# Scheduling of the accumulating DMAs that add the two expert-output ranks into `out_s` on the Pool queue

A Trainium2 kernel in raw Bass, reviewed for correctness before it was run.

## The reference

~~~python
import numpy as np
import jax
import jax.numpy as jnp
def _softmax(x, axis=-1):
    return jax.nn.softmax(x, axis=axis)
def _gelu(x):
    return jax.nn.gelu(x, approximate=True)
def _silu(x):
    return jax.nn.silu(x)
def _sigmoid(x):
    return jax.nn.sigmoid(x)
def _layernorm(x, axis=-1, eps=1e-05):
    m = jnp.mean(x, axis=axis, keepdims=True)
    v = jnp.var(x, axis=axis, keepdims=True)
    return (x - m) / jnp.sqrt(v + eps)
def _scatter_add(tgt, idx, src, axis=0):
    return tgt.at[idx].add(src)
def _segment_sum(src, seg, n):
    return jax.ops.segment_sum(src, seg, n)
kernel_name = 'mk_adj_ffn_d1_adj_r2_a5049e'
def setup_inputs(seed: int=0):
    np.random.seed(seed)
    _w = jnp.asarray
    def _rec_inputs():
        import jax
        import jax.numpy as jnp
        _gk = jax.random.key(seed)
        x = -8.776e-05 + 1 * jax.random.normal(jax.random.fold_in(_gk, 1), (10000, 128), jnp.float32)
        _a = jax.random.bernoulli(jax.random.fold_in(_gk, 2), 0.0008, (10000, 10000))
        _a = jnp.logical_or(_a, jnp.swapaxes(_a, -1, -2))
        _a = jnp.logical_or(_a, jnp.eye(10000, dtype=bool))
        _af = _a.astype(jnp.float32)
        _af = _af * jax.random.uniform(jax.random.fold_in(_gk, 3), (10000, 10000), jnp.float32, 0.05, 1)
        adj = _af
        return (x, adj)
    x, adj = _rec_inputs()
    def _L0_gnn_setup():
        import jax, jax.numpy as jnp
        import numpy as np
        N_USER = 10000
        N_ITEM = 10000
        HID = 128
        key = jax.random.key(seed)
        k1, k2, k3, k4, k5, k6, k7 = jax.random.split(key, 7)
        scale = 1.0 / np.sqrt(HID)
        return {'user_feat': jax.random.normal(k1, (N_USER, HID), dtype=jnp.float32), 'item_feat': jax.random.normal(k2, (N_ITEM, HID), dtype=jnp.float32), 'adj': jax.random.uniform(k3, (N_USER, N_ITEM), dtype=jnp.float32), 'W_item': jax.random.uniform(k4, (HID, HID), dtype=jnp.float32, minval=-scale, maxval=scale), 'b_item': jax.random.uniform(k5, (HID,), dtype=jnp.float32, minval=-scale, maxval=scale), 'W_user': jax.random.uniform(k6, (HID, HID), dtype=jnp.float32, minval=-scale, maxval=scale), 'b_user': jax.random.uniform(k7, (HID,), dtype=jnp.float32, minval=-scale, maxval=scale)}
    _L0_gnn_all = _L0_gnn_setup()
    _L0_gnn_in = {k: v for k, v in _L0_gnn_all.items() if k in ('item_feat', 'W_item', 'b_item', 'W_user', 'b_user')}
    del _L0_gnn_all
    def _L0_ffn_setup():
        import jax, jax.numpy as jnp
        import numpy as np
        B, T, D, H, E = (16, 2048, 128, 256, 8)
        key = jax.random.key(seed)
        ks = jax.random.split(key, 5)
        x = jax.random.normal(ks[0], (B, T, D), dtype=jnp.float32)
        gate_w = jax.random.normal(ks[1], (D, E), dtype=jnp.float32) * 0.02
        gate_b = jnp.zeros((E,), dtype=jnp.float32)
        W1 = jax.random.normal(ks[2], (E, D, H), dtype=jnp.float32) * 0.02
        b1 = jnp.zeros((E, H), dtype=jnp.float32)
        W2 = jax.random.normal(ks[3], (E, H, D), dtype=jnp.float32) * 0.02
        b2 = jnp.zeros((E, D), dtype=jnp.float32)
        return {'x': x, 'gate_w': gate_w, 'gate_b': gate_b, 'W1': W1, 'b1': b1, 'W2': W2, 'b2': b2}
    _L0_ffn_all = _L0_ffn_setup()
    _L0_ffn_in = {k: v for k, v in _L0_ffn_all.items() if k in ('gate_w', 'gate_b', 'W1', 'b1', 'W2', 'b2')}
    del _L0_ffn_all
    return {'x': x, 'adj': adj, 'L0_gnn_item_feat': _L0_gnn_in['item_feat'], 'L0_gnn_W_item': _L0_gnn_in['W_item'], 'L0_gnn_b_item': _L0_gnn_in['b_item'], 'L0_gnn_W_user': _L0_gnn_in['W_user'], 'L0_gnn_b_user': _L0_gnn_in['b_user'], 'L0_ffn_gate_w': _L0_ffn_in['gate_w'], 'L0_ffn_gate_b': _L0_ffn_in['gate_b'], 'L0_ffn_W1': _L0_ffn_in['W1'], 'L0_ffn_b1': _L0_ffn_in['b1'], 'L0_ffn_W2': _L0_ffn_in['W2'], 'L0_ffn_b2': _L0_ffn_in['b2']}
def reference(x, adj, L0_gnn_item_feat, L0_gnn_W_item, L0_gnn_b_item, L0_gnn_W_user, L0_gnn_b_user, L0_ffn_gate_w, L0_ffn_gate_b, L0_ffn_W1, L0_ffn_b1, L0_ffn_W2, L0_ffn_b2):
    import jax
    import jax.numpy as jnp
    def _L0_gnn_ref(user_feat, item_feat, adj, W_item, b_item, W_user, b_user):
        import jax, jax.numpy as jnp
        import numpy as np
        N_USER = 10000
        N_ITEM = 10000
        HID = 128
        h = item_feat @ W_item.T + b_item
        b = user_feat @ W_user.T + b_user
        return jax.nn.relu(adj @ h + b)
    def _L0_ffn_ref(x, gate_w, gate_b, W1, b1, W2, b2):
        import jax, jax.numpy as jnp
        import numpy as np
        B, T, D, H, E = (16, 2048, 128, 256, 8)
        Bb, Tt, Dd = x.shape
        Ee = gate_w.shape[1]
        xf = x.reshape(-1, Dd)
        N = xf.shape[0]
        logits = xf @ gate_w + gate_b
        probs = jax.nn.softmax(logits, axis=-1)
        top2_vals, top2_idx = jax.lax.top_k(probs, 2)
        cw = jnp.zeros((N, Ee), dtype=xf.dtype).at[jnp.arange(N)[:, None], top2_idx].add(top2_vals)
        def step(acc, params):
            w1, bb1, w2, bb2, we = params
            h = jax.nn.gelu(xf @ w1 + bb1, approximate=False)
            y = h @ w2 + bb2
            return (acc + we[:, None] * y, None)
        out, _ = jax.lax.scan(step, jnp.zeros_like(xf), (W1, b1, W2, b2, cw.T))
        return out.reshape(Bb, Tt, Dd)
    x = x + _L0_gnn_ref(_layernorm(x, axis=-1), L0_gnn_item_feat, adj, L0_gnn_W_item, L0_gnn_b_item, L0_gnn_W_user, L0_gnn_b_user)
    x = x + _L0_ffn_ref(_layernorm(x, axis=-1)[None], L0_ffn_gate_w, L0_ffn_gate_b, L0_ffn_W1, L0_ffn_b1, L0_ffn_W2, L0_ffn_b2)[0]
    return x
_drawn_inputs = setup_inputs
def setup_inputs(seed=0):
    import zlib
    import numpy as np
    out = dict(_drawn_inputs(seed))
    spreads = {'L0_ffn_gate_b': (0.0, 0.72), 'L0_ffn_b1': (0.0, 0.8), 'L0_ffn_b2': (0.0, 0.535)}
    factors = {'L0_ffn_gate_w': 4.074, 'L0_ffn_W1': 8.0, 'L0_ffn_W2': 8.0}
    for name, (base, spread) in spreads.items():
        noise = np.random.default_rng([zlib.crc32(name.encode()), seed]).standard_normal(out[name].shape)
        drawn = base * np.exp(spread * noise) if base else spread * noise
        out[name] = jnp.asarray(drawn.astype(out[name].dtype))
    for name, factor in factors.items():
        out[name] = (out[name] * factor).astype(out[name].dtype)
    return out
~~~

## The kernel before

This version passed the check below.

Parts that the change does not touch are left out, as marked.

~~~python
import concourse.bass as bass
from concourse import mybir
from concourse.alu_op_type import AluOpType as ALU
from contextlib import ExitStack
F32 = mybir.dt.float32
F32R = mybir.dt.float32r
I32 = mybir.dt.int32
U32 = mybir.dt.uint32
ACT = mybir.ActivationFunctionType
AX = mybir.AxisListType
P = 128
N_USER, N_ITEM, D, HID, E = 10000, 10000, 128, 256, 8
BLOCKS = 20
UB = N_USER // BLOCKS
SUBS = 4
TS = UB // SUBS
KT = N_ITEM // P
TAIL = N_ITEM - KT * P
KC = 3
CH = KT // KC
NCH = BLOCKS * CH
RAW, HIS, LOS = 6, 3, 2
TAILP = 96
EPS = 1e-5
FEAT = 2
FW = FEAT * KC * P
S = 17
GROUPS = [(0, 12), (12, S)]
T = 512
def most_tiles(blocks):
    return (2 * blocks * UB - E) // T + E
NTG = [most_tiles(hi - lo) for lo, hi in GROUPS]
NT = sum(NTG)
CAP = [((hi - lo) * UB + T + SUBS - 1) // SUBS * SUBS for lo, hi in GROUPS]
ROW0 = [0, E * CAP[0] + T]
SPARE0 = [ROW0[g] + E * CAP[g] for g in range(2)]
ZROWS = SPARE0[1] + T
ZDUMP = P - TS
W = 132
RANK = S * T
PAIRS = 6
DUMP = 2 * RANK
ND = (BLOCKS - S) * E
NTHR = max(hi - lo for lo, hi in GROUPS) * UB // T + 1
CWR = 32
# ... lines 46 to 48 left out
TABLE_AT = (17, 18, 19)
XT_LOAD, X1S_STORE, TAIL_LOAD, XTOK_LOAD = 8, 10, 20, 25
LAG = 2
GS = 19
RS = 6
BIAS = 6
XR = 8
FILL_AT = [(hi + 1) * CH + 4 for lo, hi in GROUPS]
FIRST_W1 = [at + E // 2 + 1 for at in FILL_AT]
STEP = [(FIRST_W1[1] - FIRST_W1[0]) / NTG[0], (NCH - 2 - FIRST_W1[1]) / NTG[1]]
W1_AT = [FIRST_W1[g] + int(STEP[g] * i) for g in range(2) for i in range(NTG[g])]
NI = NT + ND
W1_AT += [NCH + d for d in range(ND)]
W2_AT = [w + 3 for w in W1_AT]
YT_AT = [w + 2 for w in W2_AT[:NT]]
ZT_AT = [w - 3 for w in W1_AT[:NT]]
SPLIT_AT = [w - (1 if o < NT else 2) for o, w in enumerate(W1_AT)]
W_LOAD = [0, 0] + [w + 5 for w in W1_AT[:NT - 2]] + [NCH - 3, NCH - 2]
ZT_LOAD = [0, 0] + [max(W1_AT[k - 2] + 5, FILL_AT[k >= NTG[0]] + E // 2) for k in range(2, NT)]
LAST = NCH + ND + 5
def lag(n):
    return min(n + LAG, max(n, NCH))
GELU_AT, EVAC_AT, YOUT_AT, ZR_AT = ([lag(n) for n in at] for at in (W1_AT[:NT], W2_AT[:NT], YT_AT, ZT_AT))
# ... lines 72 to 77 left out
def build(nc, adj, adj_tail, x_tok, x_t, feat_t, feat_tail, wi_t, bb, bsel_d, wu_t, gate_w, gate_b,
          w12, b12, b2, ident_d, tri_d, w8_d, base_d, dest_d, sel_d, ints_d, idx_d, out_s, out_d, zs, rr):
    ctx = ExitStack()
    with ctx:
        def sb(name, shape, dt=F32):
            return ctx.enter_context(nc.sbuf_tensor("s_" + name, shape, dt))
        def sem(name):
            return ctx.enter_context(nc.semaphore(name))
# ... lines 86 to 130 left out
        b2p = sb("b2p", [CWR, D], F32R)
        ints = sb("ints", [1, NTHR + NTG[0] + E * E])
        fill = early[:, :].rearrange("p (s w) -> p s w", w=W)
        bn = sb("bn", [P, 2 * SUBS, 6])
# ... lines 135 to 147 left out
        nt_t = sb("nt_t", [1, 3, E])
        tbl = sb("tbl", [1, 4, NTG[0]])
        tab = sb("tab", [1, 2, NT], I32)
        fillat = sb("fillat", [1, 2, E], I32)
        big = gt[0:1, :, :].rearrange("p a n -> p (a n)")[:, 0:NTG[0] * E]
        lg, zz, ez, pr, kk, pr2, slot, msk = (gt[:, i, :].rearrange("p (s e) -> p s e", e=E) for i in range(8))
        def bank(name):
            return ctx.enter_context(nc.psum_tensor("p_" + name, [P, 512], F32))
# ... lines 156 to 197 left out
        NL = 13
# ... lines 199 to 233 left out
        def _(sp):
# ... lines 235 to 273 left out
            def load_zt(k):
# ... lines 275 to 277 left out
                if k == 0:
                    sp.wait_ge(filled, 16 * E)
                    sp.wait_ge(spare_filled, 16 * 2)
                if k == NTG[0]:
                    sp.wait_ge(filled, 2 * 16 * E)
                r = sp.value_load(tab[0:1, 0, k:k + 1], min_val=0, max_val=ZROWS - T)
# ... lines 284 to 366 left out
            sp.wait_ge(stored, 16 * (BLOCKS - S))
            sp.wait_ge(rank0_added, 16 * (PAIRS + 1))
            sp.wait_ge(rank1_added, 16 * (PAIRS + 1))
        @block.tensor
        def _(pe):
# ... lines 372 to 811 left out
        def _(dve):
# ... lines 813 to 960 left out
            NG = NTG[0]
            thr, iota, low = ints[:, 0:NTHR], ints[:, NTHR:NTHR + NG], ints[:, NTHR + NG:]
            def table(g_, part):
                first, n, t0 = sum(NTG[:g_]), NTG[g_], 13 * g_
                row0 = base0[0:1, g_ * E:(g_ + 1) * E]
                if part == 0:
# ... lines 967 to 1038 left out
                v = dg(d).rearrange("p (h n) -> p h n", h=2)
                tt(v, v, dwbc(d)[:, 0:UB].unsqueeze(1).to_broadcast([P, 2, UB]), ALU.mult).then_inc(gw_made, 1)
            def dense_rest(d):
                dve.wait_ge(gh_made, NT + d + 1)
                tt(dgl(d), dg(d), dgh(d).bitcast(F32), ALU.subtract).then_inc(gl_made, 1)
            def dense_out(q):
                dve.wait_ge(w2_done, NT + E * (q - S + 1))
                x = xt[:, q % 3, :]
                tt(x, dy(q)[:, 0:UB], x, ALU.add).then_inc(out_made, 1)
            def items(n):
                for k in range(NT):
                    if GELU_AT[k] == n:
                        g_rest(k)
                for k in range(NT):
                    if ZR_AT[k] == n:
                        ext(k)
                        z_rest(k)
                for k in range(NT):
                    if YOUT_AT[k] == n:
                        y_out(k)
                for o in range(NT + 2):
                    if SPLIT_AT[o] == n:
                        w_rest(o)
            def post(p, c):
                if c == X1_AT:
                    make_x1(p)
                if c == BN2_AT:
                    stats2(p)
                if c == LG_AT:
                    logits(p)
                if c == SOFT_AT:
                    softmax(p)
                if c == TOP1_AT:
                    top(p, 0)
                if c == TOP2_AT:
                    top(p, 1)
                    mask(p)
                if c == SLOT_AT and p < S:
                    slots(p)
            dve.wait_ge(bb_round, 1)
            tt(bbp[:, :], bbs[:, :], bbh[:, :].bitcast(F32), ALU.subtract).then_inc(bb_lo, 1)
            dve.wait_ge(bb_lo, 1)
            nc.vector.tensor_copy(bbp[0:2, :], bbh[0:2, :].bitcast(F32)).then_inc(bb_split, 1)
            h_rest(0)
            h_rest(1)
            for n in range(LAST):
                b, c = n // CH, n % CH
                if n < NCH:
                    lo_chunk(n)
                if b == 0:
                    if c + 2 < CH:
                        h_rest(c + 2)
                    if c + 2 == CH:
                        dve.wait_ge(h_hi_made, CH + 1)
                        m = h_tail[64:TAILP, :]
                        tt(m, y[0][64:TAILP, 0:D], m.bitcast(F32), ALU.subtract).then_inc(h_made, 1)
                    if c == 8:
                        dve.wait_ge(gsum_done, 1)
                        nc.vector.scalar_tensor_tensor(out=gatec[:, :], in0=small[:, 0:E], scalar=-1.0 / D,
                                                       in1=gatew[:, :], op0=ALU.mult, op1=ALU.add)\
                            .then_inc(gatec_made, 1)
                        nc.vector.tensor_copy(base[:, :], base0[:, 0:E]).then_inc(base_set, 1)
                    if c == 9:
                        dve.wait_ge(late_loaded, 16 * NL)
                        nc.vector.tensor_copy(idx[:, :], idx0[:, :])
                    if c == 16:
                        dve.wait_ge(b2_hi, 1)
                        tt(b2p[:, :], yt[0:CWR, 0:D], zh[0:CWR, 0:D].bitcast(F32), ALU.subtract).then_inc(b2_lo, 1)
                        dve.wait_ge(b2_lo, 1)
                        nc.vector.tensor_copy(b2p[0:CWR // 2, :], zh[0:CWR // 2, 0:D].bitcast(F32))\
                            .then_inc(b2_split, 1)
                if n < NCH and c == BN1_AT + (4 if b == 0 else 0):
                    stats1(b)
                if b >= 1 and n < NCH:
                    post(b - 1, c)
                if n < NCH:
                    if c == BN2_AT + (3 if b == 0 else 0):
                        variances(b)
                    if c == FIN_AT + (3 if b == 0 else 0):
                        shifts(b)
                    if c == TAILLO_AT:
                        tail_rest(b)
                for g_ in range(2):
                    for i in range(3):
                        if n == GROUPS[g_][1] * CH + TABLE_AT[i]:
                            table(g_, i)
                if n == NCH:
                    make_x1(BLOCKS - 1)
                items(n)
                d = n - NCH
                if d == -1:
                    dz_rest(S)
                if 0 <= d < ND:
                    scale(d)
                if 0 <= d - 1 < ND:
                    dense_rest(d - 1)
                if 0 <= d and d + 2 < E:
                    w_rest(NT + d + 2)
                if d >= E + 3 and (d - 3) % E == 0:
                    dense_out(S + (d - 3) // E - 1)
                if d == 1:
                    stats2(BLOCKS - 1)
                    variances(BLOCKS)
                if d == 4:
                    shifts(BLOCKS)
                if d == 3:
                    dz_rest(S + 1)
                if d == 6:
                    logits(BLOCKS - 1)
                if d == 10:
                    dz_rest(S + 2)
                    softmax(BLOCKS - 1)
                if d == 11:
                    top(BLOCKS - 1, 0)
                if d == 12:
                    top(BLOCKS - 1, 1)
                if d == 13:
                    mask(BLOCKS - 1)
        @block.gpsimd
        def _(pool):
            gp = nc.gpsimd
            def power_of_rs(j):
                lo, hi = SUBS if j == 0 else 0, SUBS if j == BLOCKS else 2 * SUBS
                pool.wait_ge(var_made, j + 1)
                if j >= 1:
                    pool.wait_ge(ln1_normed, j)
                if j >= 2:
                    pool.wait_ge(ln2_normed, j - 1)
                    pool.wait_ge(z_made, j - 1)
                gp.tensor_tensor(rs[0:TS, 1, lo:hi], rs[0:TS, 5, lo:hi], mhalf[0:TS, lo:hi], ALU.pow)\
                    .then_inc(pow_made, 1)
            def power(p):
                pool.wait_ge(z_made, p + 1)
                gp.tensor_tensor(gt[0:TS, 2, :], ebase[0:TS, :], gt[0:TS, 1, :], ALU.pow).then_inc(ez_made, 1)
            def add_rank(i, k):
                blocks = GROUPS[0][1] // PAIRS
                first, last = (i * blocks, (i + 1) * blocks) if i < PAIRS else GROUPS[1]
                if k == 0:
                    pool.wait_ge(rr_zeroed, 16 * 3)
                    pool.wait_ge(x1_stored, 16 * last)
                    for j in range(2):
                        pool.wait_ge(sent[j], 16 * SUBS * tiles_of(j, NTG[0] if i < PAIRS else NT))
                else:
                    pool.wait_ge(rank0_added, 16 * (i + 1))
                rows_of = slice(first * T, last * T), slice(k * RANK + first * T, k * RANK + last * T)
                out, new = (t[rows, :].rearrange("(p s) d -> p (s d)", p=P) for t, rows in zip((out_s, rr), rows_of))
                gp.dma_start(out, new, max_dma_last_dim=8192, accum_op=ALU.add).then_inc((rank0_added, rank1_added)[k], 16)
            def scatter(p):
                pool.wait_ge(slots_made, p + 1)
                pool.wait_ge(rows_ready, 2 * (p + 1))
                pool.wait_ge(rows_copied, p + 1)
                for k in range(2):
                    for s in range(SUBS):
                        j = k * SUBS + s
                        gp.indirect_dma_start(
                            out=zs[:, :],
                            out_offset=bass.IndirectOffsetOnAxis(ap=idx[:, j:j + 1].bitcast(U32), axis=0),
                            in_=rows[k][:, s, :], in_offset=None).then_inc(scattered, 16)
            def send(k):
                pool.wait_ge(y_made, k + 1)
                pool.wait_ge(ext_made, 2 * (k + 1))
                for s in range(SUBS):
                    gp.indirect_dma_start(
                        out=rr[:, :],
                        out_offset=bass.IndirectOffsetOnAxis(ap=dests[:, k % XR, s:s + 1].bitcast(U32), axis=0),
                        in_=yrows(k)[:, s * D:(s + 1) * D], in_offset=None).then_inc(sent[k % 2], 16)
            gp.memset(ones[:, :], 1.0).then_inc(sets, 1)
            gp.memset(mhalf[:, :], -0.5)
            gp.memset(ebase[:, :], 2.718281828459045).then_inc(sets, 1)
            gp.memset(rows[0][:, :, :], 0.0).then_inc(sets, 1)
            gp.memset(rows[1][:, :, :], 0.0).then_inc(sets, 1)
            pool.wait_ge(sets, 4)
            pool.wait_ge(late_loaded, 16 * NL)
            for i in range(2):
                gp.tensor_scalar(pads[:, i, :], dest0[:, :], float(DUMP + i * T), None, ALU.add).then_inc(spare_set, 1)
            pool.wait_ge(tri_round, 2)
            gp.memset(x1s[:, :], 0.0).then_inc(spare_set, 1)
            power_of_rs(0)
            pool.wait_ge(spare_set, 3)
            for n in range(LAST):
                b, c = n // CH, n % CH
                if 1 <= b and n < NCH:
                    p = b - 1
                    if c == BN2_AT:
                        power_of_rs(b)
                    if c == LG_AT:
                        power(p)
                    if c == SLOT_AT and p < S:
                        scatter(p)
                if n == 2 * CH:
                    pool.wait_ge(h_prod, CH + 1)
                    pool.wait_ge(gsum_done, 1)
                    pool.wait_ge(bb_split, 1)
                    gp.memset(fill, 0.0).then_inc(fill_set, 1)
                    pool.wait_ge(fill_set, 1)
                    gp.tensor_scalar(fill[:, :, D + 1], dest0[:, :], float(DUMP + 2 * T), None, ALU.add)\
                        .then_inc(fill_set, 1)
                for k in range(NT):
                    if YOUT_AT[k] == n:
                        send(k)
                        i = k - NTG[0] - 1
                        if 0 <= i < 2 * PAIRS:
                            add_rank(i % PAIRS, i // PAIRS)
            power_of_rs(BLOCKS)
            power(BLOCKS - 1)
            add_rank(PAIRS, 0)
            add_rank(PAIRS, 1)
def kernel(**inputs):
    import numpy as np
    import concourse.bacc as bacc
    from concourse.bass_utils import run_bass_kernel_spmd as run
    def f(name):
        return np.asarray(inputs[name])
    cut = KT * P
    adj = f("adj")
    a = adj[:, :cut].reshape(BLOCKS, UB, CH, KC, P).transpose(0, 2, 4, 3, 1)
    a = np.ascontiguousarray(a).reshape(BLOCKS, CH, P, KC * UB)
    at = adj[:, cut:].reshape(BLOCKS, UB, TAIL).transpose(0, 2, 1)
    tail = np.zeros((BLOCKS, TAILP, UB), np.float32)
    x = f("x")
    xtok = np.zeros((BLOCKS, P, SUBS, D), np.float32)
    xtok[:, :TS] = x.reshape(BLOCKS, SUBS, TS, D).transpose(0, 2, 1, 3)
    feat = f("L0_gnn_item_feat")
    feat_tail = np.zeros((P, TAILP), np.float32)
    bsel = np.zeros((4, P + TAILP), np.float32)
    bsel[[0, 2], :P] = 1.0
    for r in (0, 32, 64):
        tail[:, r:r + TAIL] = at
        tail[:, r + TAIL] = 1.0
        feat_tail[:, r:r + TAIL] = feat[cut:].T
        bsel[[0, 2], P + r:P + r + TAIL] = 1.0
        bsel[[1, 3], P + r + TAIL] = 1.0
    n_feat = CH // FEAT
    sel = np.zeros((2 * E, E), np.float32)
    for e in range(E):
        sel[[e, E + e], e] = 1.0
    tri = np.zeros((P, 2 * P), np.float32)
    tri[:, :P] = np.arange(P)[:, None] < np.arange(P)[None, :]
    tri[:, P:] = 1.0
    low = (np.arange(E)[None, :] <= np.arange(E)[:, None]).astype(np.float32)
    ints = np.concatenate([np.arange(NTHR) * T, np.arange(NTG[0]), low.reshape(-1)]).astype(np.float32)
    past = np.zeros((P, 2 * SUBS), np.float32)
    past[TS:] = ZROWS + np.arange(ZDUMP * 2 * SUBS).reshape(ZDUMP, -1)
    w12 = np.zeros((E, P, 2 * HID), np.float32)
    w12[:, :, :HID] = f("L0_ffn_W1")
    w12[:, :, HID:] = f("L0_ffn_W2").reshape(E, 2, P, D).transpose(0, 2, 1, 3).reshape(E, P, HID)
    bi, bu = f("L0_gnn_b_item"), f("L0_gnn_b_user")
    arrays = {
        "adj": a,
        "adj_tail": tail,
        "x_tok": xtok.reshape(BLOCKS, P, SUBS * D),
        "x_t": x.reshape(BLOCKS, UB, D).transpose(0, 2, 1),
        "feat_t": feat[:cut].reshape(n_feat, cut // n_feat, D).transpose(0, 2, 1),
        "feat_tail": feat_tail,
        "wi_t": f("L0_gnn_W_item").T,
        "bb": np.stack([bi, bu, bi, bu]),
        "bsel": bsel,
        "wu_t": f("L0_gnn_W_user").T,
        "gate_w": f("L0_ffn_gate_w"),
        "gate_b": np.tile(f("L0_ffn_gate_b"), (P, SUBS)),
        "w12": w12,
        "b12": np.concatenate([f("L0_ffn_b1").reshape(E, 2, P), f("L0_ffn_b2").reshape(E, 1, P)], 1).transpose(0, 2, 1),
        "b2": np.tile(f("L0_ffn_b2"), (CWR // E, 1)),
        "ident": np.eye(P, dtype=np.float32),
        "tri": tri,
        "w8": np.tile(np.arange(E, 0, -1).astype(np.float32), (P, 1)),
        "base": np.tile(np.concatenate([ROW0[i] + np.arange(E) * CAP[i] for i in range(2)]).astype(np.float32), (P, 1)),
        "dest": np.arange(P * SUBS).reshape(P, SUBS).astype(np.float32),
        "sel": sel,
        "ints": ints.reshape(1, -1),
        "idx": past,
    }
    arrays = {k: np.ascontiguousarray(v) for k, v in arrays.items()}
    nc = bacc.Bacc("TRN2", target_bir_lowering=False, num_devices=1, dynamic_dma_scratch_size=4096)
    args = [nc.dram_tensor(k, v.shape, F32, kind="ExternalInput").ap() for k, v in arrays.items()]
    out_s = nc.dram_tensor("out_s", (S * T, D), F32, kind="ExternalOutput").ap()
    out_d = nc.dram_tensor("out_d", (BLOCKS - S, D, UB), F32, kind="ExternalOutput").ap()
    zs = nc.dram_tensor("zs", (ZROWS + ZDUMP * 2 * SUBS, W), F32, kind="Internal").ap()
    rr = nc.dram_tensor("rr", (DUMP + 2 * T, D), F32, kind="Internal").ap()
    build(nc, *args, out_s, out_d, zs, rr)
    r = run(nc, [arrays], core_ids=[0])
    first = r.results[0]["out_s"].reshape(S, P, SUBS, D)[:, :TS].transpose(0, 2, 1, 3).reshape(S * UB, D)
    rest = r.results[0]["out_d"].transpose(0, 2, 1).reshape((BLOCKS - S) * UB, D)
    return np.ascontiguousarray(np.concatenate([first, rest]))
~~~

## The change

The routed expert rows land in `rr`, one region per rank, and must be added onto the stored `x1` rows in `out_s`. This version takes those accumulating DMAs out of the loop that sends expert tiles and issues them together once all tiles are sent and the last `power` step is done. All seven rank-0 adds go first and the seven rank-1 adds follow. Each rank-1 add still waits for its rank-0 partner, and the send loop has less to do.

~~~diff
--- before.py
+++ after.py
@@ -1235,15 +1235,13 @@
                         .then_inc(fill_set, 1)
                 for k in range(NT):
                     if YOUT_AT[k] == n:
                         send(k)
-                        i = k - NTG[0] - 1
-                        if 0 <= i < 2 * PAIRS:
-                            add_rank(i % PAIRS, i // PAIRS)
             power_of_rs(BLOCKS)
             power(BLOCKS - 1)
-            add_rank(PAIRS, 0)
-            add_rank(PAIRS, 1)
+            for k in range(2):
+                for i in range(PAIRS + 1):
+                    add_rank(i, k)
 def kernel(**inputs):
     import numpy as np
     import concourse.bacc as bacc
     from concourse.bass_utils import run_bass_kernel_spmd as run
~~~

## The check

The check is the build for the chip, then a run in the instruction-level simulator with its race detector on. The run must end, and the outputs must be finite and agree with the reference within bounds. The ways it can end:

A. it passes
B. a data race: two accesses to the same memory (SBUF, PSUM or DRAM) that nothing orders, a PSUM bank conflict among them
C. a semaphore race: a wait that different increments can meet, or an increment or clear that is not ordered with a wait and can change what the wait sees
D. deadlock or hang: instructions wait on each other for ever, whether the build finds the cycle, the simulator stops, or the run times out
E. NaN or inf turns up in an output or on the way
F. wrong values: finite, but they differ from the reference by more than the check allows
G. a read of memory that was never written or still holds another tile's data, or an access out of bounds
H. the build refuses the kernel: no space, an operand or instruction that the hardware rules do not allow, or a check of the builder such as low-precision accumulation
I. the chip stops the program with an error

## The review, before the run

**Coverage.** The old loop used `i = k - NTG[0] - 1`, with NTG = [31, 17] and NT = 48. That issued (0..5, rank 0) at k = 32..37 and (0..5, rank 1) at k = 38..43, then the `PAIRS` pair at the end. The new loops issue i = 0..6 for k = 0, then for k = 1. These are the same 14 DMAs, each issued once. SP ends on `16 * (PAIRS + 1)` = 112 for both semaphores, and seven increments of 16 give exactly that.

**Order on `out_s`.** A rank-0 add needs the `x1` store, ordered by `pool.wait_ge(x1_stored, 16 * last)`. `last` is 2, 4, .., 12 and then 17, and the threshold for 17 is 272. A rank-1 add follows its rank-0 add through `pool.wait_ge(rank0_added, 16 * (i + 1))`. Pairs cover disjoint rows: 1024 each for i < 6, and 2560 for blocks 12 to 16. Adds of different i therefore never touch the same bytes.

**Order on `rr`.** Before the rank-0 adds, Pool waits on `sent[0]` and `sent[1]`. For i < 6 the thresholds are 16·4·16 = 1024 and 16·4·15 = 960. For i = 6 they are 1536 each, which is every send. All sends are already issued, so the waits can be met. Group 1 sends still in flight write rows of blocks 12 to 16 or dump rows, never rows read by i < 6. Rank 1 has no `sent` wait of its own, but it follows those waits in Pool program order. `rr_zeroed` is still waited for in full. The earlier version made its first 33 sends before any such wait in `add_rank`.

**Least trusted place: partial waits on `rank0_added`.** Seven rank-0 DMAs are now issued back to back on one semaphore, and the first rank-1 add then waits for only 16. The Trainium skill's DMA page warns that two DMAs in flight on one semaphore can fill a partial count together, before the earlier one has landed. On silicon this margin is thinner than before.

For the check, the comparison with the passing version matters. It also issued six rank-0 adds with no wait on `rank0_added`, and then waited for 16, 32 and so on. A checker that rejected any partial wait over several Pool-queue DMAs should have rejected that too.

The simulated timing changes. The adds used to be about 2.4 chunks apart; now they overlap. The first six are equal in size and issued in index order, and the larger one is last. If whole completions arrive in queue order, count 16(i+1) means add i is done. Only mixed partial completions, or a checker that looks at what is in flight, would make this B or C.

**Deadlock.** `power_of_rs(BLOCKS)` and `power(BLOCKS - 1)` wait on `var_made`, `ln1_normed`, `ln2_normed` and `z_made`. None of these depends on an add in the code shown. In that code the only consumers of the add semaphores are Pool itself and SP's final waits. Moving the adds later cannot close a cycle there.

**Send loop.** `send` keeps its `y_made` and `ext_made` waits. The removed waits concerned only earlier tiles, the zeroing, the `x1` stores and `rank0_added`. Sends 0 to 32 already ran without them, so reuse of `dests` and `yrows` must be guarded elsewhere.

**Descriptor load.** Up to six adds can be queued with the last sends. A 128-row pattern gives few data descriptors per engine, more for the 2560-row add. The scatters already put eight indirect DMAs in a row on this queue, so overflow looks unlikely.

**Shapes and numerics.** The access patterns are unchanged. The sum is still `x1 + rank0 + rank1` in that order, so values should not move. No new memory is read. The loop variables reuse `k` and `i` only after the earlier loop is finished, and the helpers take parameters.

Chances: A 77%, B 7%, C 10%, D 2%, E 0.5%, F 1.5%, G 0.5%, H 1%, I 0.5%.

Forecast: A.

## The result

The version failed with a semaphore race.

~~~text
SemaphoreRace: Pool (I-20386) waits for semaphore $197 rank0_added >= 16, which can be met by Pool (I-20354) (incremented it to 16) and also by Pool (I-20384) (incremented it to 112): on hardware the wait may pass after either.
~~~

## The repair

A later version passed the same check. Against the failing version:

~~~diff
--- before.py
+++ after.py
@@ -1173,19 +1173,19 @@
             def add_rank(i, k):
                 blocks = GROUPS[0][1] // PAIRS
                 first, last = (i * blocks, (i + 1) * blocks) if i < PAIRS else GROUPS[1]
                 if k == 0:
                     pool.wait_ge(rr_zeroed, 16 * 3)
                     pool.wait_ge(x1_stored, 16 * last)
                     for j in range(2):
                         pool.wait_ge(sent[j], 16 * SUBS * tiles_of(j, NTG[0] if i < PAIRS else NT))
                 else:
-                    pool.wait_ge(rank0_added, 16 * (i + 1))
+                    pool.wait_ge(rank0_added, 16 * (PAIRS + 1))
                 rows_of = slice(first * T, last * T), slice(k * RANK + first * T, k * RANK + last * T)
                 out, new = (t[rows, :].rearrange("(p s) d -> p (s d)", p=P) for t, rows in zip((out_s, rr), rows_of))
                 gp.dma_start(out, new, max_dma_last_dim=8192, accum_op=ALU.add).then_inc((rank0_added, rank1_added)[k], 16)
             def scatter(p):
                 pool.wait_ge(slots_made, p + 1)
                 pool.wait_ge(rows_ready, 2 * (p + 1))
                 pool.wait_ge(rows_copied, p + 1)
                 for k in range(2):
                     for s in range(SUBS):
~~~

## Why

**The fault.** The change issues all seven rank-0 adds before the first rank-1 add:

`for k in range(2): for i in range(PAIRS + 1): add_rank(i, k)`

All seven increment one semaphore through `.then_inc((rank0_added, rank1_added)[k], 16)`. The unchanged line in `add_rank` then has the first rank-1 add wait for `rank0_added` with `16 * (i + 1)`, which for i = 0 is 16. That threshold is meant to say "rank-0 add 0 has landed". It names a count, though, and seven DMAs feed the count.

**The message.** Only i = 0 gives a threshold of 16, so the waiter is `add_rank(0, 1)`. The two increments named bring the count to 16 and to 112 = 7 · 16, which fits the first and the last rank-0 add. The numbers agree. A rank-0 call issues four waits and one DMA, and 20384 − 20354 = 30 = 6 · 5 instructions, six calls apart. Nothing on Pool between those calls waits for an add to complete. All seven can therefore be open when the wait is reached, and the wait does not tell which of them met it.

**How a partial count misleads.** The Trainium skill's DMA page says that a DMA runs on up to 16 engines, that each posts its own +1, and that two DMAs in flight on one semaphore can fill a count together. If eight engines have finished adds 0 and 1, the count is 16 while the other eight may still owe their part of add 0. Rank-1 add 0 would then be issued on the same 1024 rows of `out_s`. The thresholds 32 to 96 for i = 1 to 5 have the same weakness. The one for i = 6 is 112, the full total, and is sound.

**Why the earlier version passed.** It had the same wait line and also issued six rank-0 adds (k = 32 to 37) before waiting for 16 at k = 38. Between any two of those adds stood a `send`, with its waits on `y_made` and `ext_made`. The steps were about 41/17 ≈ 2.4 chunks apart, so the first add preceded the first wait by six steps.

The seventh add came only after the six partial waits. One explanation is likely. The sends' waits may have given the checker an order, through lines left out above. The evidence does not settle it.

**The repair.** One line changes: the rank-1 wait becomes `16 * (PAIRS + 1)` = 112. Seven DMAs add 16 each and nothing shown adds more, so 112 is reached only when every engine of every rank-0 add has posted. No subset can meet it.

This is a cure rather than a silencing of the check. Every rank-0 add has landed before any rank-1 add is issued, and that covers the row ranges of all seven pairs. The first rank-1 add makes the wait do its work, and the six later ones find it already met. The cost is that rank-1 add 0 now waits for the large group-1 add as well.

The repair relies on the new loop order. In the earlier placement rank-1 adds 0 to 5 came before `add_rank(PAIRS, 0)`. A wait for 112 there would have had only 96 to draw on and would never have been met (not run).

`rank1_added` needed no change: in the code shown only SP waits on it, for the full 112. The waits on `rr_zeroed`, `x1_stored` and `sent` play no part in the reported race.

## On a chip

Harm is possible: the DMA page says that partial counts can be filled by several DMAs together and that a write that lands between an accumulate's read and its write is lost, so a rank-0 or rank-1 contribution could go missing from `out_s`. How likely that is was not shown, since six other adds are queued between the two adds of a pair, and the page guarantees order only through the completion semaphore.

## The review in hindsight

The review named the cause, "partial waits on `rank0_added`", as its least trusted place, cited the right rule, and still chose A with C at 10%.

The step that went wrong is the weight put on "A checker that rejected any partial wait over several Pool-queue DMAs should have rejected that too." The sentence holds for a checker that rejects every partial wait, but the forecast leaned on it as if the earlier pass had approved the wait line itself. That pass covered the line together with its placement: a `send`, with waits on `y_made` and `ext_made`, stood between any two rank-0 adds, and the seventh add came after the partial waits. The change removed exactly that.

The other prop, "If whole completions arrive in queue order", was assumed against the same DMA page, which says completions are per engine and not ordered by queue. Listing what stands between the first rank-0 increment and the wait for 16 would have shown seven increments of one semaphore and no wait on any of them.

The coverage, the deadlock reasoning and the totals of 112 were right.

## What to carry to other kernels

When DMAs are moved so that several on one semaphore are issued back to back, recheck every wait on that semaphore below the full total, because engines post separately and a partial count does not say which DMA landed. Where no wait stands between them, wait for the sum of everything issued so far, or give each DMA in flight its own semaphore. A wait that passed under one spacing is not proven for a tighter one. Before raising a threshold to the total, check that every increment it counts is issued ahead of the wait.
